# Attention kernel with layernorm: the leaky-relu buffer is folded into a per-block maximum with a computed mask shift, and all adjacency masks are made by ScalarE ahead of use

A Trainium2 kernel in raw Bass, reviewed for correctness before it was run.

## The reference

~~~python
import numpy as np
import jax
import jax.numpy as jnp
def _softmax(x, axis=-1):
    return jax.nn.softmax(x, axis=axis)
def _gelu(x):
    return jax.nn.gelu(x, approximate=True)
def _silu(x):
    return jax.nn.silu(x)
def _sigmoid(x):
    return jax.nn.sigmoid(x)
def _layernorm(x, axis=-1, eps=1e-05):
    m = jnp.mean(x, axis=axis, keepdims=True)
    v = jnp.var(x, axis=axis, keepdims=True)
    return (x - m) / jnp.sqrt(v + eps)
def _scatter_add(tgt, idx, src, axis=0):
    return tgt.at[idx].add(src)
def _segment_sum(src, seg, n):
    return jax.ops.segment_sum(src, seg, n)
kernel_name = 'mk_adj_resnorm_d1_adj_r2_fb9445'
def setup_inputs(seed: int=0):
    np.random.seed(seed)
    _w = jnp.asarray
    def _rec_inputs():
        import jax
        import jax.numpy as jnp
        _gk = jax.random.key(seed)
        x = -9.806e-05 + 1 * jax.random.normal(jax.random.fold_in(_gk, 1), (4096, 64), jnp.float32)
        _w = (1.0 + jnp.arange(4096, dtype=jnp.float32)) ** (-0.5)
        _w = _w / _w.mean()
        _pij = jnp.clip(0.000488281 * _w[:, None] * _w[None, :], 0.0, 1.0)
        _a = jax.random.uniform(jax.random.fold_in(_gk, 2), (4096, 4096)) < _pij
        adj = _a.astype(jnp.int32)
        return (x, adj)
    x, adj = _rec_inputs()
    def _L0_gnn_setup():
        import jax, jax.numpy as jnp
        import numpy as np
        ALPHA = 0.2
        NEG_BIG = -9000000000000000.0
        key = jax.random.key(seed)
        k1, k2, k3, k4, k5 = jax.random.split(key, 5)
        N, M, F_in, F_out = (4096, 4096, 64, 64)
        item_embs = jax.random.normal(k1, (N, F_in), dtype=jnp.float32)
        entity_embs = jax.random.normal(k2, (M, F_in), dtype=jnp.float32)
        adj = jax.random.randint(k3, (N, M), 0, 2, dtype=jnp.int32)
        W = jax.random.normal(k4, (F_in, F_out), dtype=jnp.float32)
        a = jax.random.normal(k5, (2 * F_out, 1), dtype=jnp.float32)
        return {'item_embs': item_embs, 'entity_embs': entity_embs, 'adj': adj, 'W': W, 'a': a}
    _L0_gnn_all = _L0_gnn_setup()
    _L0_gnn_in = {k: v for k, v in _L0_gnn_all.items() if k in ('entity_embs', 'W', 'a')}
    del _L0_gnn_all
    return {'x': x, 'adj': adj, 'L0_gnn_entity_embs': _L0_gnn_in['entity_embs'], 'L0_gnn_W': _L0_gnn_in['W'], 'L0_gnn_a': _L0_gnn_in['a']}
def reference(x, adj, L0_gnn_entity_embs, L0_gnn_W, L0_gnn_a):
    import jax
    import jax.numpy as jnp
    def _L0_gnn_ref(item_embs, entity_embs, adj, W, a):
        import jax, jax.numpy as jnp
        import numpy as np
        ALPHA = 0.2
        NEG_BIG = -9000000000000000.0
        F_out = W.shape[1]
        Wh = item_embs @ W
        We = entity_embs @ W
        a1 = a[:F_out, 0]
        a2 = a[F_out:, 0]
        scores = (Wh @ a1)[:, None] + (We @ a2)[None, :]
        e = jnp.where(scores > 0, scores, ALPHA * scores)
        e = jnp.where(adj > 0, e, NEG_BIG)
        attention = jax.nn.softmax(e, axis=1)
        entity_emb_weighted = attention @ entity_embs
        h_prime = entity_emb_weighted + item_embs
        return jax.nn.elu(h_prime)
    x = _layernorm(x + _L0_gnn_ref(x, L0_gnn_entity_embs, adj, L0_gnn_W, L0_gnn_a), axis=-1)
    return x
_drawn_inputs = setup_inputs
def setup_inputs(seed=0):
    import zlib
    import numpy as np
    out = dict(_drawn_inputs(seed))
    spreads = {}
    factors = {}
    for name, (base, spread) in spreads.items():
        noise = np.random.default_rng([zlib.crc32(name.encode()), seed]).standard_normal(out[name].shape)
        drawn = base * np.exp(spread * noise) if base else spread * noise
        out[name] = jnp.asarray(drawn.astype(out[name].dtype))
    for name, factor in factors.items():
        out[name] = (out[name] * factor).astype(out[name].dtype)
    return out
~~~

## The kernel before

This version passed the check below.

~~~python
import numpy as np
import concourse.bass as bass
from concourse import mybir
from contextlib import ExitStack
P = 128
N, M, F = 4096, 4096, 64
SIZES = (5, 8, 8, 7, 4)
T = max(SIZES)
NG = len(SIZES)
TILE0 = [sum(SIZES[:g]) for g in range(NG)]
NT = N // P
NB = M // P
H = M // 2
HB = NB // 2
HALVES = [(g, f, t) for g in range(NG) for f in range(2) for t in range(SIZES[g])]
RING = 26
AHEAD = 4
SLOTS = 5
PARTS = 6
SUM_BLOCKS = 7
FIRST_BY_ACT = 5
LEAKY_AHEAD = 3
ACC_AT = LEAKY_AHEAD + 1
SUMS_AT = 8
ELU_AT = 16
TURNED = 4
LEAKY_EACH = 4
LAG = 3
FA = F + 1
ALPHA = 0.2
BIG = 8192.0
EPS = 1e-5
def attention_layernorm(nc, x, adj, ent_blocks, turned_in, weights_in, out):
    fp32, bf16 = mybir.dt.float32, mybir.dt.bfloat16
    ALU, ACT, AX = mybir.AluOpType, mybir.ActivationFunctionType, mybir.AxisListType
    def rows(a, g):
        part = a[P * TILE0[g]:P * (TILE0[g] + SIZES[g]), :]
        return part.rearrange("(p t) m -> p t m", p=P)
    ctx = ExitStack()
    with ctx:
        def sb(name, shape, dt):
            return ctx.enter_context(nc.sbuf_tensor(name, shape, dt))
        def sem(name):
            return ctx.enter_context(nc.semaphore(name))
        mask = sb("mask", [P, RING, H], bf16)
        qn = sb("qn", [P, M], bf16)
        found = sb("found", [P, H], bf16)
        pb = sb("pb", [P, N], fp32)
        ent_sb = sb("ent_sb", [P, NB, FA], fp32)
        x_sb = sb("x_sb", [P, T, F], fp32)
        leaky = sb("leaky", [P, SLOTS, P * T], fp32)
        wts = sb("wts", [P, SLOTS, P * T], fp32)
        diag = sb("diag", [P, 2, T, P], bf16)
        ident = sb("ident", [P, P], bf16)
        w_sb = sb("w_sb", [F, 2 * F + 2], fp32)
        a_rep = sb("a_rep", [F, 2, P], fp32)
        wa_rep = sb("wa_rep", [P, 2, P], fp32)
        wa2_row = sb("wa2_row", [P, F], fp32)
        onesf = sb("onesf", [P, P], fp32)
        identf = sb("identf", [P, P], fp32)
        acc_sb = sb("acc_sb", [FA, P * T], fp32)
        qcol = sb("qcol", [P, NB], fp32)
        q_hi = sb("q_hi", [P, NB], fp32)
        q_lo = sb("q_lo", [P, NB], fp32)
        pcol = sb("pcol", [P, NT], fp32)
        qm = sb("qm", [P, 2], fp32)
        qg = sb("qg", [P, 2], fp32)
        margin = sb("margin", [P, 1], fp32)
        qabs = sb("qabs", [P, 1], fp32)
        qrange = sb("qrange", [P, 1], fp32)
        qmin_neg = sb("qmin_neg", [P, 1], fp32)
        qmin = sb("qmin", [P, 1], fp32)
        qinv = sb("qinv", [P, 1], fp32)
        qoff = sb("qoff", [P, 1], fp32)
        top = sb("top", [P, 2, NT], fp32)
        empty = sb("empty", [P, NT], fp32)
        st = sb("st", [P, 4, T], fp32)
        ent_sum = sb("ent_sum", [P, FA], fp32)
        h = sb("h", [P, T, FA], fp32)
        e = sb("e", [P, T, F], fp32)
        y = sb("y", [P, T, F], fp32)
        total = sb("total", [P, T], fp32)
        minus1 = sb("minus1", [P, T], fp32)
        mean = sb("mean", [P, T], fp32)
        var = sb("var", [P, T], fp32)
        rstd = sb("rstd", [P, T], fp32)
        mhalf = sb("mhalf", [P, T], fp32)
        y_out = sb("y_out", [P, T, F], fp32)
        ent_wa2 = wts[:, 0:2, :].rearrange("p s (b f) -> p (s b) f", f=F)
        turned = mask[:, RING - TURNED:RING, :].rearrange("p t m -> p (t m)").bitcast(fp32)
        X = [ctx.enter_context(nc.psum_tensor(f"X{i}", [P, P * T], fp32)) for i in range(3)]
        acc = [ctx.enter_context(nc.psum_tensor(f"acc{i}", [P, 512], fp32)) for i in range(2)]
        bank = [X[i][:, 512 * k:512 * k + 512] for i in range(3) for k in range(2)] + [a[:, :] for a in acc]
        w_in = sem("w_in")
        cols_in = [sem(f"cols_in{k}") for k in range(2)]
        ent_in = sem("ent_in")
        adj_in = [sem(f"adj_in{i}") for i in range(AHEAD)]
        x_in = sem("x_in")
        out_done = sem("out_done")
        ident_done = sem("ident_done")
        const_done = sem("const_done")
        wa_zero = sem("wa_zero")
        wa_mm = sem("wa_mm")
        wa_done = sem("wa_done")
        rep_done = sem("rep_done")
        qcol_step = sem("qcol_step")
        qmax_done = sem("qmax_done")
        q_all = sem("q_all")
        q_step = sem("q_step")
        q_parts = sem("q_parts")
        scale_done = sem("scale_done")
        q_mm = sem("q_mm")
        p_mm = sem("p_mm")
        q_lo_rows = sem("q_lo_rows")
        q_hi_rows = sem("q_hi_rows")
        p_rows = sem("p_rows")
        pcol_mm = sem("pcol_mm")
        pcol_done = sem("pcol_done")
        sum_mm = sem("sum_mm")
        sum_done = sem("sum_done")
        top_done = sem("top_done")
        dve_mask_done = sem("dve_mask_done")
        act_mask_done = sem("act_mask_done")
        st_step = sem("st_step")
        diag_done = sem("diag_done")
        x_done = sem("x_done")
        leaky_done = sem("leaky_done")
        leaky_dve_done = sem("leaky_dve_done")
        z_done = sem("z_done")
        w_done = sem("w_done")
        w_used = sem("w_used")
        acc_free = sem("acc_free")
        sums_done = sem("sums_done")
        sums_free = sem("sums_free")
        ep_step = sem("ep_step")
        att_done = sem("att_done")
        elu_step = sem("elu_step")
        elu_done = sem("elu_done")
        y_done = sem("y_done")
        last_step = sem("last_step")
        last_att_done = sem("last_att_done")
        last_elu_done = sem("last_elu_done")
        last_var_done = sem("last_var_done")
        last_rstd_done = sem("last_rstd_done")
        last_done = sem("last_done")
        block = ctx.enter_context(nc.Block())
        SUMS = LAG + 3
        passes = []
        for g in range(NG):
            passes += [(g, b) for b in range(SUMS)] + [(g - 1, None)] * (g > 0) + [(g, b) for b in range(SUMS, NB)]
        passes.append((NG - 1, None))
        place = {at: n for n, at in enumerate(passes)}
        def slot(g, b):
            return X[place[g, b] % len(X)]
        def searched(g, b):
            return 0 if g + 1 == NG else -(-(b + 1) * 2 * SIZES[g + 1] // NB)
        qneg = top[:, 0, 0:NB]
        def sums_at(t):
            return slice(512 * (t // 4) + FA * (t % 4), 512 * (t // 4) + FA * (t % 4) + FA)
        def cols(g):
            return P * SIZES[g]
        def acc_parts(g):
            return [(a, min(512, cols(g) - 512 * a)) for a in range(-(-cols(g) // 512))]
        def by_act(n):
            g = HALVES[n][0]
            if g == 0:
                return n >= FIRST_BY_ACT
            if g == 1:
                return n % 2 == 1
            return g < NG - 1 and n % 4 == 3
        def leaky_by_dve(g, b):
            return g == NG - 1 or g == NG - 2 and b % LEAKY_EACH == LEAKY_EACH - 1
        def leaky_of(dve_ones, g, b):
            return sum(leaky_by_dve(k // NB, k % NB) == dve_ones for k in range(NB * g + b + 1))
        def masks_of(act_ones, n):
            return sum(by_act(m) == act_ones for m in range(n + 1))
        def mask_made(engine, n):
            engine.wait_ge(act_mask_done if by_act(n) else dve_mask_done, masks_of(by_act(n), n))
        def blocks_before(n):
            g, f, _ = HALVES[n]
            return NB * g + HB * (f + 1)
        def halves_before(g):
            return 2 * TILE0[g]
        @block.sync
        def _(sp):
            sp.dma_start(w_sb[:, :], weights_in).then_inc(w_in, 16)
            sp.dma_start(ent_sb[:, :, 0:F], ent_blocks).then_inc(ent_in, 16)
            for k in range(2):
                sp.dma_start(turned[:, H * k:H * k + H], turned_in[:, H * k:H * k + H]).then_inc(cols_in[k], 16)
            sp.dma_start(x_sb[:, 0:SIZES[0], :], rows(x, 0)).then_inc(x_in, 16)
            for g in range(NG):
                if g < NG - 1:
                    sp.wait_ge(y_done, g + 1)
                else:
                    sp.wait_ge(last_done, 1)
                sp.dma_start(rows(out, g), y_out[:, 0:SIZES[g], :]).then_inc(out_done, 16)
                if g + 1 < NG:
                    sp.dma_start(x_sb[:, 0:SIZES[g + 1], :], rows(x, g + 1)).then_inc(x_in, 16)
            sp.wait_ge(out_done, 16 * NG)
        @block.gpsimd
        def _(pool):
            pool.memset(ident[:, :], 0.0).then_inc(ident_done, 1)
            pool.memset(identf[:, :], 0.0).then_inc(ident_done, 1)
            pool.memset(minus1[:, :], -1.0).then_inc(ident_done, 1)
            pool.wait_ge(ident_done, 3)
            pool.affine_select(out=identf[:, :], in_=identf[:, :], compare_op=ALU.not_equal, fill=1.0,
                               base=0, pattern=[[-1, P]], channel_multiplier=1).then_inc(ident_done, 1)
            pool.affine_select(out=ident[:, :], in_=ident[:, :], compare_op=ALU.not_equal, fill=1.0,
                               base=0, pattern=[[-1, P]], channel_multiplier=1).then_inc(ident_done, 1)
            def load(n):
                g, f, t = HALVES[n]
                if n == RING - TURNED:
                    pool.wait_ge(pcol_mm, 2)
                if n >= RING and (n == RING or blocks_before(n - RING) != blocks_before(n - RING - 1)):
                    pool.wait_ge(x_done, blocks_before(n - RING))
                if n >= AHEAD:
                    mask_made(pool, n - AHEAD)
                pool.dma_start(mask[:, n % RING, :], rows(adj, g)[:, t, H * f:H * f + H]).then_inc(adj_in[n % AHEAD], 16)
            chained = [0]
            def chain(ins):
                chained[0] += 1
                ins.then_inc(ep_step, 1)
                pool.wait_ge(ep_step, chained[0])
            def add_up(to_sum, src, n):
                width = F // 2
                while width:
                    to = e[:, 0:n, 0:width] if width > 1 else to_sum[:, 0:n].unsqueeze(2)
                    chain(pool.tensor_tensor(to, src[:, 0:n, 0:width], src[:, 0:n, width:2 * width], ALU.add))
                    src, width = e, width // 2
            def finish(g, part):
                n = SIZES[g]
                y_g, e_g, x_gr = y[:, 0:n, :], e[:, 0:n, :], x_sb[:, 0:n, :]
                small = lambda a: a[:, 0:n]
                spread = lambda a: a[:, 0:n].unsqueeze(2).to_broadcast([P, n, F])
                if part == 0:
                    h_g, none = h[:, 0:n, 0:F], empty[:, TILE0[g]:TILE0[g] + n]
                    pool.wait_ge(diag_done, g + 1)
                    pool.wait_ge(sum_done, 1)
                    chain(pool.tensor_tensor(e_g, ent_sum[:, 0:F].unsqueeze(1).to_broadcast([P, n, F]),
                                             none.unsqueeze(2).to_broadcast([P, n, F]), ALU.mult))
                    chain(pool.tensor_scalar(small(total), none, float(M), 0.0, ALU.mult, ALU.add))
                    pool.wait_ge(sums_free, g + 1)
                    chain(pool.tensor_tensor(small(total).unsqueeze(2), small(total).unsqueeze(2), h[:, 0:n, F:FA], ALU.add))
                    chain(pool.tensor_tensor(h_g, h_g, e_g, ALU.add))
                    pool.wait_ge(x_in, 16 * (g + 1))
                    chain(pool.tensor_tensor(small(total), small(total), small(minus1), ALU.pow))
                    chain(pool.tensor_tensor(y_g, h_g, spread(total), ALU.mult))
                    pool.tensor_tensor(y_g, y_g, x_gr, ALU.add).then_inc(att_done, 1)
                elif part == 1:
                    pool.wait_ge(elu_done, g + 1)
                    chain(pool.tensor_tensor(y_g, y_g, e_g, ALU.add))
                    chain(pool.tensor_tensor(y_g, y_g, x_gr, ALU.add))
                elif part == 2:
                    add_up(mean, y, n)
                    chain(pool.tensor_scalar(small(mean), small(mean), 1.0 / F, 0.0, ALU.mult, ALU.add))
                elif part == 3:
                    chain(pool.tensor_tensor(y_g, y_g, spread(mean), ALU.subtract))
                    chain(pool.tensor_tensor(e_g, y_g, y_g, ALU.mult))
                elif part == 4:
                    add_up(var, e, n)
                    chain(pool.tensor_scalar(small(var), small(var), 1.0 / F, EPS, ALU.mult, ALU.add))
                    chain(pool.tensor_tensor(small(rstd), small(var), small(mhalf), ALU.pow))
                else:
                    if g >= 1:
                        pool.wait_ge(out_done, 16 * g)
                    pool.tensor_tensor(y_out[:, 0:n, :], y_g, spread(rstd), ALU.mult).then_inc(y_done, 1)
            pool.wait_ge(w_in, 16)
            pool.wait_ge(ent_in, 16)
            for n in range(AHEAD):
                load(n)
            pool.wait_ge(qmax_done, 2)
            pool.partition_all_reduce(qg[:, :], qm[:, :], P, bass.bass_isa.ReduceOp.max).then_inc(q_all, 1)
            parts = []
            for g in range(NG - 1):
                first = halves_before(g + 2) + searched(g + 1, SUMS) - 1 + AHEAD if g + 2 < NG else len(HALVES)
                parts += [(first + (part and part + 1), g, part) for part in range(PARTS)]
            for n in range(AHEAD, len(HALVES)):
                load(n)
                while parts[0][0] == n:
                    finish(*parts.pop(0)[1:])
            for _, g, part in parts:
                finish(g, part)
            n = SIZES[NG - 1]
            pool.wait_ge(last_var_done, 1)
            pool.tensor_tensor(rstd[:, 0:n], var[:, 0:n], mhalf[:, 0:n], ALU.pow).then_inc(last_rstd_done, 1)
        @block.scalar
        def _(act):
            act.wait_ge(const_done, 2)
            act.activation(rstd[:, :], mhalf[:, :], ACT.Exp)
            act.wait_ge(scale_done, 1)
            for c in range(4, 8):
                act.wait_ge(q_mm, c + 1)
                act.activation(qn[:, 512 * c:512 * c + 512], bank[c], ACT.Identity, bias=qoff[:, :],
                               scale=qinv[:, :]).then_inc(q_hi_rows, 1)
            for c in range(8):
                act.wait_ge(p_mm, c + 1)
                act.activation(pb[:, 512 * c:512 * c + 512], bank[c], ACT.Copy,
                               scale=1 - ALPHA).then_inc(p_rows, 1)
            act.wait_ge(p_rows, 8)
            act.wait_ge(q_parts, 1)
            def signs(n):
                part = mask[:, n % RING, :]
                act.wait_ge(adj_in[n % AHEAD], 16 * (n // AHEAD + 1))
                act.activation(part, part, ACT.Sign).then_inc(act_mask_done, 1)
            def weights(g, b):
                part = wts[:, (NB * g + b) % SLOTS, 0:cols(g)]
                act.wait_ge(z_done, NB * g + b + 1)
                act.activation(part, part, ACT.Exp, bias=q_lo[:, b:b + 1]).then_inc(w_done, 1)
            def relus(g, b):
                act.activation(leaky[:, (NB * g + b) % SLOTS, 0:cols(g)], pb[:, P * TILE0[g]:P * TILE0[g] + cols(g)],
                               ACT.Relu, bias=q_hi[:, b:b + 1]).then_inc(leaky_done, 1)
            def elu(g):
                y_g, e_g = y[:, 0:SIZES[g], :], e[:, 0:SIZES[g], :]
                act.wait_ge(att_done, g + 1)
                act.activation(e_g, y_g, ACT.Relu, scale=-1.0).then_inc(elu_step, 1)
                act.wait_ge(elu_step, 2 * g + 1)
                act.activation(e_g, e_g, ACT.Exp, scale=-1.0).then_inc(elu_step, 1)
                act.activation(y_g, y_g, ACT.Relu)
                act.wait_ge(elu_step, 2 * g + 2)
                act.activation(e_g, e_g, ACT.Copy, bias=-1.0).then_inc(elu_done, 1)
            def take_acc(g):
                act.wait_ge(w_used, NB * g + NB)
                if g:
                    act.wait_ge(sums_done, g)
                for a, n in acc_parts(g):
                    ins = act.activation(acc_sb[:, 512 * a:512 * a + n], acc[a][0:FA, 0:n], ACT.Copy)
                ins.then_inc(acc_free, 1)
            def take_sums(g):
                act.wait_ge(sums_done, g + 1)
                for k in range(0, SIZES[g], 4):
                    n = min(4, SIZES[g] - k)
                    ins = act.activation(h[:, k:k + n, :].rearrange("p t f -> p (t f)"),
                                         slot(g, None)[:, 128 * k:128 * k + FA * n], ACT.Copy)
                ins.then_inc(sums_free, 1)
            for n in range(halves_before(1)):
                if by_act(n):
                    signs(n)
            for g in range(NG):
                for b in range(NB):
                    if g and b == ACC_AT:
                        take_acc(g - 1)
                    if g and b == SUMS_AT:
                        take_sums(g - 1)
                    if g and b == ELU_AT:
                        elu(g - 1)
                    for n in range(searched(g, b - 1), searched(g, b)):
                        if by_act(halves_before(g + 1) + n):
                            signs(halves_before(g + 1) + n)
                    if b >= LEAKY_AHEAD:
                        weights(g, b - LEAKY_AHEAD)
                    elif g:
                        weights(g - 1, NB + b - LEAKY_AHEAD)
                    if not leaky_by_dve(g, b):
                        relus(g, b)
            for b in range(NB - LEAKY_AHEAD, NB):
                weights(NG - 1, b)
            take_acc(NG - 1)
            act.wait_ge(last_att_done, 1)
            e_last = e[:, 0:SIZES[NG - 1], :]
            act.activation(e_last, e_last, ACT.Exp).then_inc(last_elu_done, 1)
        @block.vector
        def _(dve):
            def clamp(n):
                part = mask[:, n % RING, :]
                dve.wait_ge(adj_in[n % AHEAD], 16 * (n // AHEAD + 1))
                dve.tensor_scalar(part, part, 1.0, 0.0, ALU.min, ALU.max).then_inc(dve_mask_done, 1)
            dve.memset(onesf[:, :], 1.0).then_inc(const_done, 1)
            dve.memset(mhalf[:, :], -0.5).then_inc(const_done, 1)
            dve.memset(wa_rep[:, :, :], 0.0).then_inc(wa_zero, 1)
            dve.memset(ent_sb[:, :, F:FA], 1.0).then_inc(const_done, 1)
            dve.wait_ge(const_done, 1)
            dve.wait_ge(w_in, 16)
            dve.tensor_tensor(a_rep[:, :, :], onesf[0:F, :].unsqueeze(1).to_broadcast([F, 2, P]),
                              w_sb[:, 2 * F:2 * F + 2].unsqueeze(2).to_broadcast([F, 2, P]), ALU.mult).then_inc(rep_done, 1)
            dve.wait_ge(wa_mm, 1)
            dve.wait_ge(wa_zero, 1)
            dve.tensor_copy(wa_rep[0:F, 0, :], bank[0][0:F, P:2 * P]).then_inc(wa_done, 1)
            dve.tensor_copy(wa_rep[F:2 * F, 1, :], bank[0][F:2 * F, 0:P]).then_inc(wa_done, 1)
            dve.tensor_copy(wa2_row[:, :], bank[0][:, 2 * P:2 * P + F]).then_inc(wa_done, 1)
            dve.wait_ge(wa_done, 3)
            dve.wait_ge(ent_in, 16)
            dve.tensor_tensor(ent_wa2[:, :, :], ent_sb[:, :, 0:F], wa2_row[:, :].unsqueeze(1).to_broadcast([P, NB, F]),
                              ALU.mult).then_inc(qcol_step, 1)
            dve.wait_ge(qcol_step, 1)
            dve.tensor_reduce(qcol[:, :], ent_wa2[:, :, :], AX.X, ALU.add).then_inc(qcol_step, 1)
            dve.wait_ge(qcol_step, 2)
            dve.tensor_reduce(qm[:, 0:1], qcol[:, :], AX.X, ALU.max).then_inc(qmax_done, 1)
            dve.tensor_scalar(qneg, qcol[:, :], -1.0, None, ALU.mult).then_inc(q_step, 1)
            dve.wait_ge(q_step, 1)
            dve.tensor_reduce(qm[:, 1:2], qneg, AX.X, ALU.max).then_inc(qmax_done, 1)
            dve.tensor_scalar(q_hi[:, :], qcol[:, :], 1 - ALPHA, None, ALU.mult)
            dve.tensor_scalar(q_lo[:, :], qcol[:, :], ALPHA, None, ALU.mult).then_inc(q_parts, 1)
            dve.wait_ge(q_all, 1)
            dve.tensor_tensor(qabs[:, :], qg[:, 0:1], qg[:, 1:2], ALU.max)
            dve.tensor_tensor(qrange[:, :], qg[:, 0:1], qg[:, 1:2], ALU.add).then_inc(q_step, 1)
            dve.wait_ge(q_step, 2)
            dve.tensor_scalar(margin[:, :], qrange[:, :], 0.01, 1e-6, ALU.mult, ALU.add).then_inc(q_step, 1)
            dve.wait_ge(q_step, 3)
            dve.scalar_tensor_tensor(margin[:, :], qabs[:, :], 1e-4, margin[:, :], ALU.mult, ALU.add).then_inc(q_step, 1)
            dve.wait_ge(q_step, 4)
            dve.tensor_tensor(qmin_neg[:, :], qg[:, 1:2], margin[:, :], ALU.add)
            dve.scalar_tensor_tensor(qrange[:, :], margin[:, :], 2.0, qrange[:, :], ALU.mult, ALU.add).then_inc(q_step, 1)
            dve.wait_ge(q_step, 5)
            dve.reciprocal(qinv[:, :], qrange[:, :]).then_inc(q_step, 1)
            dve.tensor_scalar(qmin[:, :], qmin_neg[:, :], -1.0, None, ALU.mult)
            dve.wait_ge(q_step, 6)
            dve.tensor_tensor(qoff[:, :], qmin_neg[:, :], qinv[:, :], ALU.mult).then_inc(scale_done, 1)
            clamp(0)
            for i in range(2):
                dve.wait_ge(q_mm, 2 * i + 2)
                dve.tensor_scalar(qn[:, 1024 * i:1024 * i + 1024], X[i][:, :], qmin_neg[:, :], qinv[:, :], ALU.add,
                                  ALU.mult).then_inc(q_lo_rows, 1)
            dve.wait_ge(q_lo_rows, 2)
            def search(n):
                if n + 1 < len(HALVES) and not by_act(n + 1):
                    clamp(n + 1)
                g, f, t = HALVES[n]
                mask_made(dve, n)
                if n:
                    dve.wait_ge(top_done, n)
                dve.tensor_tensor_reduce(out=found[:, :], in0=mask[:, n % RING, :], in1=qn[:, H * f:H * f + H],
                                         scale=1.0, scalar=0.0, op0=ALU.mult, op1=ALU.max,
                                         accum_out=top[:, f, TILE0[g] + t:TILE0[g] + t + 1]).then_inc(top_done, 1)
            def make_diag(g):
                m = SIZES[g]
                s = slice(TILE0[g], TILE0[g] + m)
                n = 6 * g
                dve.wait_ge(top_done, halves_before(g) + 2 * m)
                dve.tensor_tensor(st[:, 3, 0:m], top[:, 0, s], top[:, 1, s], ALU.max).then_inc(st_step, 1)
                dve.wait_ge(st_step, n + 1)
                dve.tensor_scalar(empty[:, s], st[:, 3, 0:m], 0.0, None, ALU.is_le)
                dve.tensor_scalar(st[:, 0, 0:m], st[:, 3, 0:m], qrange[:, :], qmin[:, :], ALU.mult, ALU.add).then_inc(st_step, 1)
                dve.wait_ge(st_step, n + 2)
                dve.tensor_tensor(st[:, 1, 0:m], st[:, 0, 0:m], pcol[:, s], ALU.add).then_inc(st_step, 1)
                dve.wait_ge(st_step, n + 3)
                dve.tensor_scalar(st[:, 2, 0:m], st[:, 1, 0:m], 0.0, 1 - ALPHA, ALU.max, ALU.mult).then_inc(st_step, 1)
                dve.wait_ge(st_step, n + 4)
                dve.scalar_tensor_tensor(st[:, 2, 0:m], st[:, 0, 0:m], ALPHA, st[:, 2, 0:m], ALU.mult, ALU.add).then_inc(st_step, 1)
                dve.wait_ge(st_step, n + 5)
                dve.tensor_scalar(st[:, 3, 0:m], st[:, 2, 0:m], -1.0, BIG, ALU.mult, ALU.add).then_inc(st_step, 1)
                dve.wait_ge(st_step, n + 6)
                dve.tensor_tensor(diag[:, g % 2, 0:m], ident[:, :].unsqueeze(1).to_broadcast([P, m, P]),
                                  st[:, 3, 0:m].unsqueeze(2).to_broadcast([P, m, P]), ALU.mult).then_inc(diag_done, 1)
            def leaky_dve(g, b):
                dve.wait_ge(z_done, NB * g + b - SLOTS + 1)
                dve.tensor_scalar(leaky[:, (NB * g + b) % SLOTS, 0:cols(g)], pb[:, P * TILE0[g]:P * TILE0[g] + cols(g)],
                                  q_hi[:, b:b + 1], 0.0, ALU.add, ALU.max).then_inc(leaky_dve_done, 1)
            def exponents(g, b):
                i, n = NB * g + b, cols(g)
                if i >= SLOTS:
                    dve.wait_ge(w_used, i - SLOTS + 1)
                dve.wait_ge(x_done, i + 1)
                mine = leaky_by_dve(g, b)
                dve.wait_ge(leaky_dve_done if mine else leaky_done, leaky_of(mine, g, b))
                dve.scalar_tensor_tensor(wts[:, i % SLOTS, 0:n], slot(g, b)[:, 0:n], -BIG, leaky[:, i % SLOTS, 0:n],
                                         ALU.add, ALU.add).then_inc(z_done, 1)
            def finish_last():
                g, n = NG - 1, SIZES[NG - 1]
                y_g, e_g, x_gr = y[:, 0:n, :], e[:, 0:n, :], x_sb[:, 0:n, :]
                spread = lambda a: a[:, 0:n].unsqueeze(2).to_broadcast([P, n, F])
                chained = [0]
                def chain(ins):
                    chained[0] += 1
                    ins.then_inc(last_step, 1)
                    dve.wait_ge(last_step, chained[0])
                dve.wait_ge(y_done, g)
                dve.wait_ge(sums_done, g + 1)
                for t in range(n):
                    row = TILE0[g] + t
                    ins = dve.scalar_tensor_tensor(h[:, t, :], ent_sum[:, :], empty[:, row:row + 1],
                                                   slot(g, None)[:, sums_at(t)], ALU.mult, ALU.add)
                chain(ins)
                chain(dve.reciprocal(total[:, 0:n], h[:, 0:n, F]))
                dve.wait_ge(x_in, 16 * (g + 1))
                chain(dve.tensor_tensor(y_g, h[:, 0:n, 0:F], spread(total), ALU.mult))
                chain(dve.tensor_tensor(y_g, y_g, x_gr, ALU.add))
                dve.tensor_scalar(e_g, y_g, 0.0, None, ALU.min).then_inc(last_att_done, 1)
                chain(dve.scalar_tensor_tensor(y_g, y_g, 0.0, x_gr, ALU.max, ALU.add))
                dve.wait_ge(last_elu_done, 1)
                chain(dve.scalar_tensor_tensor(y_g, e_g, -1.0, y_g, ALU.add, ALU.add))
                chain(dve.tensor_reduce(mean[:, 0:n], y_g, AX.X, ALU.add))
                chain(dve.scalar_tensor_tensor(y_g, spread(mean), -1.0 / F, y_g, ALU.mult, ALU.add))
                chain(dve.tensor_tensor(e_g, y_g, y_g, ALU.mult))
                chain(dve.tensor_reduce(var[:, 0:n], e_g, AX.X, ALU.add))
                dve.tensor_scalar(var[:, 0:n], var[:, 0:n], 1.0 / F, EPS, ALU.mult, ALU.add).then_inc(last_var_done, 1)
                dve.wait_ge(last_rstd_done, 1)
                dve.wait_ge(out_done, 16 * g)
                dve.tensor_tensor(y_out[:, 0:n, :], y_g, spread(rstd), ALU.mult).then_inc(last_done, 1)
            def supertile(g):
                if leaky_by_dve(g, 0):
                    leaky_dve(g, 0)
                for b in range(NB):
                    for n in range(searched(g, b - 1), searched(g, b)):
                        search(halves_before(g + 1) + n)
                        if n == 2 * SIZES[g + 1] - 1:
                            make_diag(g + 1)
                    if b + 1 < NB and leaky_by_dve(g, b + 1):
                        leaky_dve(g, b + 1)
                    exponents(g, b)
            for n in range(2 * SIZES[0]):
                if n == SIZES[0]:
                    dve.wait_ge(q_hi_rows, 4)
                search(n)
            dve.wait_ge(pcol_mm, 1)
            dve.tensor_copy(pcol[:, 0:SIZES[0]], acc[0][:, 512 - NT:512 - NT + SIZES[0]]).then_inc(pcol_done, 1)
            dve.wait_ge(pcol_done, 1)
            make_diag(0)
            dve.wait_ge(pcol_mm, 2)
            dve.tensor_copy(pcol[:, SIZES[0]:NT], acc[1][:, 512 - NT + SIZES[0]:512]).then_inc(pcol_done, 1)
            dve.wait_ge(sum_mm, 1)
            dve.tensor_reduce(ent_sum[:, :], acc[1][:, 0:FA * SUM_BLOCKS].rearrange("p (b f) -> p f b", f=FA),
                              AX.X, ALU.add).then_inc(sum_done, 1)
            for g in range(NG):
                supertile(g)
            finish_last()
        @block.tensor
        def _(pe):
            pe.wait_ge(w_in, 16)
            pe.wait_ge(rep_done, 1)
            pe.matmul(bank[0][:, 0:2 * P], w_sb[:, 0:2 * F], a_rep[:, :, :].rearrange("f k m -> f (k m)"),
                      start=True, stop=True)
            pe.matmul(bank[0][:, 2 * P:2 * P + F], a_rep[:, 1, :], w_sb[:, 0:F], start=True, stop=True).then_inc(wa_mm, 1)
            pe.wait_ge(wa_done, 3)
            for c in range(8):
                if c % 4 == 0:
                    pe.wait_ge(cols_in[c // 4], 16)
                pe.matmul(bank[c], wa_rep[:, 0, :], turned[:, 512 * c:512 * c + 512], start=True, stop=True).then_inc(q_mm, 1)
            for c in range(8):
                if c < 4:
                    pe.wait_ge(q_lo_rows, c // 2 + 1)
                else:
                    pe.wait_ge(q_hi_rows, c - 3)
                pe.matmul(bank[c], wa_rep[:, 1, :], turned[:, 512 * c:512 * c + 512], start=True, stop=True).then_inc(p_mm, 1)
            def p_cols(a, first, last):
                for t in range(first, last):
                    ins = pe.matmul(acc[a][:, 512 - NT + t:512 - NT + t + 1], turned[:, P * t:P * t + P],
                                    wa_rep[:, 1, 0:1], start=True, stop=True)
                ins.then_inc(pcol_mm, 1)
            pe.wait_ge(p_rows, 7)
            p_cols(0, 0, SIZES[0])
            pe.wait_ge(p_rows, 8)
            pe.wait_ge(ent_in, 16)
            pe.wait_ge(const_done, 3)
            for b in range(0, NB, SUM_BLOCKS):
                k = min(SUM_BLOCKS, NB - b)
                ins = pe.matmul(acc[1][:, 0:FA * k], onesf[:, :], ent_sb[:, b:b + k, :].rearrange("p b f -> p (b f)"),
                                start=(b == 0), stop=(b + k >= NB))
            ins.then_inc(sum_mm, 1)
            p_cols(1, SIZES[0], NT)
            pe.wait_ge(pcol_done, 1)
            pe.wait_ge(ident_done, 5)
            def slot_free(g, b):
                n = place[g, b] - len(X)
                if n >= 0:
                    before, block = passes[n]
                    if block is None:
                        pe.wait_ge(sums_free, before + 1)
                    else:
                        pe.wait_ge(z_done, NB * before + block + 1)
            def turn(g, b):
                first = halves_before(g) + SIZES[g] * (b // HB)
                slot_free(g, b)
                for t in range(SIZES[g]):
                    ins = pe.matmul(slot(g, b)[:, P * t:P * t + P],
                                    mask[:, (first + t) % RING, P * (b % HB):P * (b % HB) + P],
                                    diag[:, g % 2, t, :], start=True, stop=True)
                ins.then_inc(x_done, 1)
            def weigh(g, b):
                i = NB * g + b
                pe.wait_ge(w_done, i + 1)
                if g and b == 0:
                    pe.wait_ge(acc_free, g)
                for a, n in acc_parts(g):
                    ins = pe.matmul(acc[a][0:FA, 0:n], ent_sb[:, b, :], wts[:, i % SLOTS, 512 * a:512 * a + n],
                                    start=(b == 0), stop=(b == NB - 1))
                ins.then_inc(w_used, 1)
            def turn_back(g):
                pe.wait_ge(acc_free, g + 1)
                slot_free(g, None)
                for t in range(SIZES[g]):
                    ins = pe.transpose(slot(g, None)[:, sums_at(t)],
                                       acc_sb[:, P * t:P * t + P], identf[0:FA, 0:FA])
                ins.then_inc(sums_done, 1)
            for g in range(NG):
                pe.wait_ge(diag_done, g + 1)
                for b in range(NB):
                    turn(g, b)
                    if g and b == SUMS - 1:
                        turn_back(g - 1)
                    if b >= LAG:
                        weigh(g, b - LAG)
                    elif g:
                        weigh(g - 1, NB + b - LAG)
            for b in range(NB - LAG, NB):
                weigh(NG - 1, b)
            turn_back(NG - 1)
def kernel(x, adj, L0_gnn_entity_embs, L0_gnn_W, L0_gnn_a):
    import concourse.bacc as bacc
    from concourse.bass_utils import run_bass_kernel_spmd
    x, adj, ent = np.asarray(x), np.asarray(adj), np.asarray(L0_gnn_entity_embs)
    w, a = np.asarray(L0_gnn_W), np.asarray(L0_gnn_a)
    parts = [x[P * a:P * (a + n)].reshape(P, n, F).transpose(2, 1, 0).reshape(F, P * n) for a, n in zip(TILE0, SIZES)]
    xT = np.concatenate(parts, axis=1)
    ent_blocks = ent.reshape(NB, P, F).transpose(1, 0, 2)
    turned_in = np.concatenate([ent.T, xT], axis=0)
    weights_in = np.concatenate([w.T, w.T, a.reshape(2, F).T], axis=1)
    arrays = {"x": x, "adj": adj, "ent_blocks": ent_blocks, "turned_in": turned_in, "weights_in": weights_in}
    arrays = {k: np.ascontiguousarray(v) for k, v in arrays.items()}
    nc = bacc.Bacc("TRN2", target_bir_lowering=False, num_devices=1)
    args = {k: nc.dram_tensor(f"{k}_dram", v.shape, mybir.dt.from_np(v.dtype), kind="ExternalInput").ap()
            for k, v in arrays.items()}
    out = nc.dram_tensor("out_dram", (N, F), mybir.dt.float32, kind="ExternalOutput").ap()
    attention_layernorm(nc, **args, out=out)
    r = run_bass_kernel_spmd(nc, [{f"{k}_dram": v for k, v in arrays.items()}], core_ids=[0])
    return r.results[0]["out_dram"]
~~~

## The change

The separate `leaky` tile is removed. VectorE computes `max(pb, q_bend) + X` in one pass, using max(0.8p, -0.8q) = relu(0.8(p+q)) - 0.8q, and the Exp bias `q_bias` restores the q term. The constant 8192 mask offset becomes a data-dependent `shift`, found from the largest p and q plus a clearance of 120, so that masked exponents underflow to zero. With the relu passes gone, ScalarE makes every 0/1 mask itself, two block steps ahead of the search, and weights each block without the old lag of three.

~~~diff
--- before.py
+++ after.py
@@ -17,19 +17,17 @@
 AHEAD = 4
 SLOTS = 5
 PARTS = 6
 SUM_BLOCKS = 7
-FIRST_BY_ACT = 5
-LEAKY_AHEAD = 3
-ACC_AT = LEAKY_AHEAD + 1
+SIGNS_AHEAD = 2
+ACC_AT = 3
 SUMS_AT = 8
 ELU_AT = 16
 TURNED = 4
-LEAKY_EACH = 4
 LAG = 3
 FA = F + 1
 ALPHA = 0.2
-BIG = 8192.0
+CLEAR = 120.0
 EPS = 1e-5
 def attention_layernorm(nc, x, adj, ent_blocks, turned_in, weights_in, out):
     fp32, bf16 = mybir.dt.float32, mybir.dt.bfloat16
     ALU, ACT, AX = mybir.AluOpType, mybir.ActivationFunctionType, mybir.AxisListType
@@ -47,9 +45,8 @@
         found = sb("found", [P, H], bf16)
         pb = sb("pb", [P, N], fp32)
         ent_sb = sb("ent_sb", [P, NB, FA], fp32)
         x_sb = sb("x_sb", [P, T, F], fp32)
-        leaky = sb("leaky", [P, SLOTS, P * T], fp32)
         wts = sb("wts", [P, SLOTS, P * T], fp32)
         diag = sb("diag", [P, 2, T, P], bf16)
         ident = sb("ident", [P, P], bf16)
         w_sb = sb("w_sb", [F, 2 * F + 2], fp32)
@@ -59,10 +56,14 @@
         onesf = sb("onesf", [P, P], fp32)
         identf = sb("identf", [P, P], fp32)
         acc_sb = sb("acc_sb", [FA, P * T], fp32)
         qcol = sb("qcol", [P, NB], fp32)
-        q_hi = sb("q_hi", [P, NB], fp32)
-        q_lo = sb("q_lo", [P, NB], fp32)
+        q_bend = sb("q_bend", [P, NB], fp32)
+        q_bias = sb("q_bias", [P, NB], fp32)
+        p_top = sb("p_top", [P, 1], fp32)
+        p_all = sb("p_all", [P, 1], fp32)
+        reach = sb("reach", [P, 1], fp32)
+        shift = sb("shift", [P, 1], fp32)
         pcol = sb("pcol", [P, NT], fp32)
         qm = sb("qm", [P, 2], fp32)
         qg = sb("qg", [P, 2], fp32)
         margin = sb("margin", [P, 1], fp32)
@@ -106,9 +107,8 @@
         qcol_step = sem("qcol_step")
         qmax_done = sem("qmax_done")
         q_all = sem("q_all")
         q_step = sem("q_step")
-        q_parts = sem("q_parts")
         scale_done = sem("scale_done")
         q_mm = sem("q_mm")
         p_mm = sem("p_mm")
         q_lo_rows = sem("q_lo_rows")
@@ -118,15 +118,18 @@
         pcol_done = sem("pcol_done")
         sum_mm = sem("sum_mm")
         sum_done = sem("sum_done")
         top_done = sem("top_done")
-        dve_mask_done = sem("dve_mask_done")
-        act_mask_done = sem("act_mask_done")
+        mask_done = sem("mask_done")
+        p_top_done = sem("p_top_done")
+        p_top_mm = sem("p_top_mm")
+        p_all_done = sem("p_all_done")
+        p_all_mm = sem("p_all_mm")
+        shift_step = sem("shift_step")
+        bias_done = sem("bias_done")
         st_step = sem("st_step")
         diag_done = sem("diag_done")
         x_done = sem("x_done")
-        leaky_done = sem("leaky_done")
-        leaky_dve_done = sem("leaky_dve_done")
         z_done = sem("z_done")
         w_done = sem("w_done")
         w_used = sem("w_used")
         acc_free = sem("acc_free")
@@ -160,28 +163,19 @@
         def cols(g):
             return P * SIZES[g]
         def acc_parts(g):
             return [(a, min(512, cols(g) - 512 * a)) for a in range(-(-cols(g) // 512))]
-        def by_act(n):
-            g = HALVES[n][0]
-            if g == 0:
-                return n >= FIRST_BY_ACT
-            if g == 1:
-                return n % 2 == 1
-            return g < NG - 1 and n % 4 == 3
-        def leaky_by_dve(g, b):
-            return g == NG - 1 or g == NG - 2 and b % LEAKY_EACH == LEAKY_EACH - 1
-        def leaky_of(dve_ones, g, b):
-            return sum(leaky_by_dve(k // NB, k % NB) == dve_ones for k in range(NB * g + b + 1))
-        def masks_of(act_ones, n):
-            return sum(by_act(m) == act_ones for m in range(n + 1))
+        steps = [(g, b) for g in range(NG) for b in range(NB)]
+        def searched_by(i):
+            g, b = steps[min(i, len(steps) - 1)]
+            return halves_before(min(g + 1, NG)) + searched(g, b)
         def mask_made(engine, n):
-            engine.wait_ge(act_mask_done if by_act(n) else dve_mask_done, masks_of(by_act(n), n))
+            engine.wait_ge(mask_done, n + 1)
         def blocks_before(n):
             g, f, _ = HALVES[n]
             return NB * g + HB * (f + 1)
         def halves_before(g):
-            return 2 * TILE0[g]
+            return 2 * sum(SIZES[:g])
         @block.sync
         def _(sp):
             sp.dma_start(w_sb[:, :], weights_in).then_inc(w_in, 16)
             sp.dma_start(ent_sb[:, :, 0:F], ent_blocks).then_inc(ent_in, 16)
@@ -286,30 +280,38 @@
         @block.scalar
         def _(act):
             act.wait_ge(const_done, 2)
             act.activation(rstd[:, :], mhalf[:, :], ACT.Exp)
+            def signs(n):
+                part = mask[:, n % RING, :]
+                act.wait_ge(adj_in[n % AHEAD], 16 * (n // AHEAD + 1))
+                act.activation(part, part, ACT.Sign).then_inc(mask_done, 1)
+            def p_row(c):
+                act.wait_ge(p_mm, c + 1)
+                act.activation(pb[:, 512 * c:512 * c + 512], bank[c], ACT.Copy,
+                               scale=1 - ALPHA).then_inc(p_rows, 1)
+            for n in range(3):
+                signs(n)
             act.wait_ge(scale_done, 1)
             for c in range(4, 8):
                 act.wait_ge(q_mm, c + 1)
                 act.activation(qn[:, 512 * c:512 * c + 512], bank[c], ACT.Identity, bias=qoff[:, :],
                                scale=qinv[:, :]).then_inc(q_hi_rows, 1)
-            for c in range(8):
-                act.wait_ge(p_mm, c + 1)
-                act.activation(pb[:, 512 * c:512 * c + 512], bank[c], ACT.Copy,
-                               scale=1 - ALPHA).then_inc(p_rows, 1)
-            act.wait_ge(p_rows, 8)
-            act.wait_ge(q_parts, 1)
-            def signs(n):
-                part = mask[:, n % RING, :]
-                act.wait_ge(adj_in[n % AHEAD], 16 * (n // AHEAD + 1))
-                act.activation(part, part, ACT.Sign).then_inc(act_mask_done, 1)
+            for c in range(3):
+                p_row(c)
+            signs(3)
+            for c in range(3, 5):
+                p_row(c)
+            signs(4)
+            for c in range(5, 8):
+                p_row(c)
+            for n in range(5, searched_by(SIGNS_AHEAD - 1)):
+                signs(n)
+            act.wait_ge(bias_done, 1)
             def weights(g, b):
                 part = wts[:, (NB * g + b) % SLOTS, 0:cols(g)]
                 act.wait_ge(z_done, NB * g + b + 1)
-                act.activation(part, part, ACT.Exp, bias=q_lo[:, b:b + 1]).then_inc(w_done, 1)
-            def relus(g, b):
-                act.activation(leaky[:, (NB * g + b) % SLOTS, 0:cols(g)], pb[:, P * TILE0[g]:P * TILE0[g] + cols(g)],
-                               ACT.Relu, bias=q_hi[:, b:b + 1]).then_inc(leaky_done, 1)
+                act.activation(part, part, ACT.Exp, bias=q_bias[:, b:b + 1]).then_inc(w_done, 1)
             def elu(g):
                 y_g, e_g = y[:, 0:SIZES[g], :], e[:, 0:SIZES[g], :]
                 act.wait_ge(att_done, g + 1)
                 act.activation(e_g, y_g, ACT.Relu, scale=-1.0).then_inc(elu_step, 1)
@@ -331,40 +333,24 @@
                     n = min(4, SIZES[g] - k)
                     ins = act.activation(h[:, k:k + n, :].rearrange("p t f -> p (t f)"),
                                          slot(g, None)[:, 128 * k:128 * k + FA * n], ACT.Copy)
                 ins.then_inc(sums_free, 1)
-            for n in range(halves_before(1)):
-                if by_act(n):
+            for i, (g, b) in enumerate(steps):
+                for n in range(searched_by(i + SIGNS_AHEAD - 1), searched_by(i + SIGNS_AHEAD)):
                     signs(n)
-            for g in range(NG):
-                for b in range(NB):
-                    if g and b == ACC_AT:
-                        take_acc(g - 1)
-                    if g and b == SUMS_AT:
-                        take_sums(g - 1)
-                    if g and b == ELU_AT:
-                        elu(g - 1)
-                    for n in range(searched(g, b - 1), searched(g, b)):
-                        if by_act(halves_before(g + 1) + n):
-                            signs(halves_before(g + 1) + n)
-                    if b >= LEAKY_AHEAD:
-                        weights(g, b - LEAKY_AHEAD)
-                    elif g:
-                        weights(g - 1, NB + b - LEAKY_AHEAD)
-                    if not leaky_by_dve(g, b):
-                        relus(g, b)
-            for b in range(NB - LEAKY_AHEAD, NB):
-                weights(NG - 1, b)
+                if g and b == ACC_AT:
+                    take_acc(g - 1)
+                if g and b == SUMS_AT:
+                    take_sums(g - 1)
+                if g and b == ELU_AT:
+                    elu(g - 1)
+                weights(g, b)
             take_acc(NG - 1)
             act.wait_ge(last_att_done, 1)
             e_last = e[:, 0:SIZES[NG - 1], :]
             act.activation(e_last, e_last, ACT.Exp).then_inc(last_elu_done, 1)
         @block.vector
         def _(dve):
-            def clamp(n):
-                part = mask[:, n % RING, :]
-                dve.wait_ge(adj_in[n % AHEAD], 16 * (n // AHEAD + 1))
-                dve.tensor_scalar(part, part, 1.0, 0.0, ALU.min, ALU.max).then_inc(dve_mask_done, 1)
             dve.memset(onesf[:, :], 1.0).then_inc(const_done, 1)
             dve.memset(mhalf[:, :], -0.5).then_inc(const_done, 1)
             dve.memset(wa_rep[:, :, :], 0.0).then_inc(wa_zero, 1)
             dve.memset(ent_sb[:, :, F:FA], 1.0).then_inc(const_done, 1)
@@ -387,10 +373,9 @@
             dve.tensor_reduce(qm[:, 0:1], qcol[:, :], AX.X, ALU.max).then_inc(qmax_done, 1)
             dve.tensor_scalar(qneg, qcol[:, :], -1.0, None, ALU.mult).then_inc(q_step, 1)
             dve.wait_ge(q_step, 1)
             dve.tensor_reduce(qm[:, 1:2], qneg, AX.X, ALU.max).then_inc(qmax_done, 1)
-            dve.tensor_scalar(q_hi[:, :], qcol[:, :], 1 - ALPHA, None, ALU.mult)
-            dve.tensor_scalar(q_lo[:, :], qcol[:, :], ALPHA, None, ALU.mult).then_inc(q_parts, 1)
+            dve.tensor_scalar(q_bend[:, :], qcol[:, :], ALPHA - 1, None, ALU.mult)
             dve.wait_ge(q_all, 1)
             dve.tensor_tensor(qabs[:, :], qg[:, 0:1], qg[:, 1:2], ALU.max)
             dve.tensor_tensor(qrange[:, :], qg[:, 0:1], qg[:, 1:2], ALU.add).then_inc(q_step, 1)
             dve.wait_ge(q_step, 2)
@@ -404,17 +389,14 @@
             dve.reciprocal(qinv[:, :], qrange[:, :]).then_inc(q_step, 1)
             dve.tensor_scalar(qmin[:, :], qmin_neg[:, :], -1.0, None, ALU.mult)
             dve.wait_ge(q_step, 6)
             dve.tensor_tensor(qoff[:, :], qmin_neg[:, :], qinv[:, :], ALU.mult).then_inc(scale_done, 1)
-            clamp(0)
             for i in range(2):
                 dve.wait_ge(q_mm, 2 * i + 2)
                 dve.tensor_scalar(qn[:, 1024 * i:1024 * i + 1024], X[i][:, :], qmin_neg[:, :], qinv[:, :], ALU.add,
                                   ALU.mult).then_inc(q_lo_rows, 1)
             dve.wait_ge(q_lo_rows, 2)
             def search(n):
-                if n + 1 < len(HALVES) and not by_act(n + 1):
-                    clamp(n + 1)
                 g, f, t = HALVES[n]
                 mask_made(dve, n)
                 if n:
                     dve.wait_ge(top_done, n)
@@ -436,25 +418,19 @@
                 dve.tensor_scalar(st[:, 2, 0:m], st[:, 1, 0:m], 0.0, 1 - ALPHA, ALU.max, ALU.mult).then_inc(st_step, 1)
                 dve.wait_ge(st_step, n + 4)
                 dve.scalar_tensor_tensor(st[:, 2, 0:m], st[:, 0, 0:m], ALPHA, st[:, 2, 0:m], ALU.mult, ALU.add).then_inc(st_step, 1)
                 dve.wait_ge(st_step, n + 5)
-                dve.tensor_scalar(st[:, 3, 0:m], st[:, 2, 0:m], -1.0, BIG, ALU.mult, ALU.add).then_inc(st_step, 1)
+                dve.tensor_scalar(st[:, 3, 0:m], st[:, 2, 0:m], -1.0, shift[:, :], ALU.mult, ALU.add).then_inc(st_step, 1)
                 dve.wait_ge(st_step, n + 6)
                 dve.tensor_tensor(diag[:, g % 2, 0:m], ident[:, :].unsqueeze(1).to_broadcast([P, m, P]),
                                   st[:, 3, 0:m].unsqueeze(2).to_broadcast([P, m, P]), ALU.mult).then_inc(diag_done, 1)
-            def leaky_dve(g, b):
-                dve.wait_ge(z_done, NB * g + b - SLOTS + 1)
-                dve.tensor_scalar(leaky[:, (NB * g + b) % SLOTS, 0:cols(g)], pb[:, P * TILE0[g]:P * TILE0[g] + cols(g)],
-                                  q_hi[:, b:b + 1], 0.0, ALU.add, ALU.max).then_inc(leaky_dve_done, 1)
             def exponents(g, b):
                 i, n = NB * g + b, cols(g)
                 if i >= SLOTS:
                     dve.wait_ge(w_used, i - SLOTS + 1)
                 dve.wait_ge(x_done, i + 1)
-                mine = leaky_by_dve(g, b)
-                dve.wait_ge(leaky_dve_done if mine else leaky_done, leaky_of(mine, g, b))
-                dve.scalar_tensor_tensor(wts[:, i % SLOTS, 0:n], slot(g, b)[:, 0:n], -BIG, leaky[:, i % SLOTS, 0:n],
-                                         ALU.add, ALU.add).then_inc(z_done, 1)
+                dve.scalar_tensor_tensor(wts[:, i % SLOTS, 0:n], pb[:, P * TILE0[g]:P * TILE0[g] + n], q_bend[:, b:b + 1],
+                                         slot(g, b)[:, 0:n], ALU.max, ALU.add).then_inc(z_done, 1)
             def finish_last():
                 g, n = NG - 1, SIZES[NG - 1]
                 y_g, e_g, x_gr = y[:, 0:n, :], e[:, 0:n, :], x_sb[:, 0:n, :]
                 spread = lambda a: a[:, 0:n].unsqueeze(2).to_broadcast([P, n, F])
@@ -486,31 +462,46 @@
                 dve.wait_ge(last_rstd_done, 1)
                 dve.wait_ge(out_done, 16 * g)
                 dve.tensor_tensor(y_out[:, 0:n, :], y_g, spread(rstd), ALU.mult).then_inc(last_done, 1)
             def supertile(g):
-                if leaky_by_dve(g, 0):
-                    leaky_dve(g, 0)
                 for b in range(NB):
                     for n in range(searched(g, b - 1), searched(g, b)):
                         search(halves_before(g + 1) + n)
                         if n == 2 * SIZES[g + 1] - 1:
                             make_diag(g + 1)
-                    if b + 1 < NB and leaky_by_dve(g, b + 1):
-                        leaky_dve(g, b + 1)
                     exponents(g, b)
-            for n in range(2 * SIZES[0]):
+            def p_columns():
+                dve.wait_ge(pcol_mm, 2)
+                dve.tensor_copy(pcol[:, 0:SIZES[0]], acc[0][:, 512 - NT:512 - NT + SIZES[0]]).then_inc(pcol_done, 1)
+                dve.tensor_copy(pcol[:, SIZES[0]:NT], acc[1][:, 512 - NT + SIZES[0]:512]).then_inc(pcol_done, 1)
+                dve.wait_ge(pcol_done, 2)
+                dve.tensor_reduce(p_top[:, :], pcol[:, :], AX.X, ALU.max).then_inc(p_top_done, 1)
+            def p_highest():
+                dve.wait_ge(p_top_mm, 1)
+                dve.tensor_reduce(p_all[0:1, :], X[2][0:1, 0:P], AX.X, ALU.max).then_inc(p_all_done, 1)
+            def find_shift():
+                dve.wait_ge(p_all_mm, 1)
+                dve.tensor_scalar(reach[:, :], X[2][:, P:P + 1], qg[:, 0:1], 0.0, ALU.add, ALU.max).then_inc(shift_step, 1)
+                dve.tensor_scalar(shift[:, :], qg[:, 0:1], ALPHA, CLEAR, ALU.mult, ALU.add).then_inc(shift_step, 1)
+                dve.wait_ge(shift_step, 2)
+                dve.scalar_tensor_tensor(shift[:, :], reach[:, :], 1 - ALPHA, shift[:, :], ALU.mult, ALU.add).then_inc(shift_step, 1)
+                dve.wait_ge(shift_step, 3)
+                dve.tensor_scalar(q_bias[:, :], qcol[:, :], shift[:, :], None, ALU.subtract).then_inc(bias_done, 1)
+            first = 2 * SIZES[0]
+            for n in range(first):
                 if n == SIZES[0]:
                     dve.wait_ge(q_hi_rows, 4)
                 search(n)
-            dve.wait_ge(pcol_mm, 1)
-            dve.tensor_copy(pcol[:, 0:SIZES[0]], acc[0][:, 512 - NT:512 - NT + SIZES[0]]).then_inc(pcol_done, 1)
-            dve.wait_ge(pcol_done, 1)
+                if n == first - 3:
+                    p_columns()
+                if n == first - 2:
+                    p_highest()
+            find_shift()
             make_diag(0)
-            dve.wait_ge(pcol_mm, 2)
-            dve.tensor_copy(pcol[:, SIZES[0]:NT], acc[1][:, 512 - NT + SIZES[0]:512]).then_inc(pcol_done, 1)
             dve.wait_ge(sum_mm, 1)
             dve.tensor_reduce(ent_sum[:, :], acc[1][:, 0:FA * SUM_BLOCKS].rearrange("p (b f) -> p f b", f=FA),
                               AX.X, ALU.add).then_inc(sum_done, 1)
+            dve.wait_ge(p_rows, 8)
             for g in range(NG):
                 supertile(g)
             finish_last()
         @block.tensor
@@ -546,10 +537,13 @@
                 ins = pe.matmul(acc[1][:, 0:FA * k], onesf[:, :], ent_sb[:, b:b + k, :].rearrange("p b f -> p (b f)"),
                                 start=(b == 0), stop=(b + k >= NB))
             ins.then_inc(sum_mm, 1)
             p_cols(1, SIZES[0], NT)
-            pe.wait_ge(pcol_done, 1)
             pe.wait_ge(ident_done, 5)
+            pe.wait_ge(p_top_done, 1)
+            pe.matmul(X[2][0:1, 0:P], p_top[:, :], identf[:, :], start=True, stop=True).then_inc(p_top_mm, 1)
+            pe.wait_ge(p_all_done, 1)
+            pe.matmul(X[2][:, P:P + 1], onesf[0:1, :], p_all[0:1, :], start=True, stop=True).then_inc(p_all_mm, 1)
             def slot_free(g, b):
                 n = place[g, b] - len(X)
                 if n >= 0:
                     before, block = passes[n]
~~~

## The check

The check is the build for the chip, then a run in the instruction-level simulator with its race detector on. The run must end, and the outputs must be finite and agree with the reference within bounds. The ways it can end:

A. it passes
B. a data race: two accesses to the same memory (SBUF, PSUM or DRAM) that nothing orders, a PSUM bank conflict among them
C. a semaphore race: a wait that different increments can meet, or an increment or clear that is not ordered with a wait and can change what the wait sees
D. deadlock or hang: instructions wait on each other for ever, whether the build finds the cycle, the simulator stops, or the run times out
E. NaN or inf turns up in an output or on the way
F. wrong values: finite, but they differ from the reference by more than the check allows
G. a read of memory that was never written or still holds another tile's data, or an access out of bounds
H. the build refuses the kernel: no space, an operand or instruction that the hardware rules do not allow, or a check of the builder such as low-precision accumulation
I. the chip stops the program with an error

## The review, before the run

**Order of the new preamble.** VectorE runs `p_columns()` after search 7, `p_highest()` after search 8 and `find_shift()` after search 9.
- `p_columns` waits `pcol_mm` 2. PE reaches that through `p_rows` 8, which needs ScalarE and the q rows but no search.
- ScalarE's signs 0 to 2 come before `scale_done`. They need only loads 0 to 2, which the pool issues before `partition_all_reduce`. No cycle.

**X[2] as scratch.**
- PE writes `X[2][0:1, 0:P]` only after `p_rows` 8, so `p_row(4)` has finished reading that bank.
- VectorE reads the row before `p_all_done`, and PE waits for that before the second matmul.
- `turn(0, 2)` has no `slot_free` wait. It sits behind `diag_done` 1, which follows the `reach` read through `shift_step`.
- Shapes are [128,1]ᵀ·[128,128] → [1,128] and [1,128]ᵀ·[1,1] → [128,1]. Only row 0 of `p_all` is written, and only that row is read.

**acc banks.** PE no longer waits `pcol_done`. Its next write there is `weigh(0, 0)`, behind `w_done` 1 and `z_done` 1. VectorE issues that exponent after the `pcol` copies and the `ent_sum` reduction. Safe.

**pb, q_bend, q_bias.**
- `dve.wait_ge(p_rows, 8)` covers `pb`.
- `q_bend` has no increment of its own. Later VectorE instructions increment `q_step` and are waited on, as with the old `q_hi`.
- `q_bias` is covered by `bias_done`. `make_diag` reads `shift` after `shift_step` 3.

**mask_done.** ScalarE alone increments it, with n in order. The ranges run 0–2, 3, 4, 5–10 (`searched_by(1)` = 11), then contiguous ranges to 64. `halves_before(NG)` is now legal and gives 64. Each adj_in lane is reloaded only after the mask of n-4 is done.

**Lookahead against the ring and the pool.** This deserves the least trust. ScalarE blocks on signs two steps early, while the pool interleaves `finish` parts that wait on ScalarE.
- Ring waits: loads 31, 36, 44, 52 and 60 need `x_done` 32, 48, 64, 80 and 96. Their signs are issued at steps 40, 50, 66, 84 and 110, where `x_done` can already have reached the step number.
- Part 0 waits `sums_free`, given at b=8, and stands behind loads 33, 49 and 61. By then signs need at most 31, 46 and 58.
- Part 1 waits `elu_done`, given at b=16, and stands behind loads 35, 51 and 63. By then signs need at most 35, 50 and 60. The first is exactly tight but holds, since load 35 is issued before that part.

**PE against ScalarE.**
- `turn(g, 8)` waits `sums_free`, which ScalarE gives at b=8 after `weights(g, 7)`. That needs `turn(g, 7)` and `w_used` up to `weigh(g, 2)`, both earlier in PE order.
- `take_acc` at b=3 waits `weigh(g-1, 31)`, which PE issues after `turn(g, 2)`. `weigh(g, 0)` follows and waits `acc_free`.
- `exponents(g, 5)` is the first to need `weigh(g, 0)`. No cycle.

**Other buffers in flight.** Each `wts` slot is rewritten after `w_used` i-4. A mask slot is reloaded after `x_done`, which also implies its search. `h`, `e` and `y` keep their earlier chains.

**Numerics.**
- p and q have a spread near 64 and maxima near 230, so `shift` is around 540.
- Masked exponents are 0.8·relu(p+q) + 0.2q - shift ≤ -120. fp32 exp vanishes below about -104, so 16 remains for rounding.
- The bf16 `diag` holds values of hundreds, with error up to about 2. It is constant along a row and cancels in the softmax.
- fp32 sums near 700 cost under 1e-4 in the exponent.
- Empty rows still get zero weights and the `ent_sum` path.

**Build rules.** `scalar_tensor_tensor` has one PSUM input, from partition 0. `tensor_scalar` with an immediate and then a pointer scalar is ordinary. SBUF use falls by 20 KiB per partition, and about 58 semaphores are used. No removed name is still referenced.

A 87%, B 3%, C 1%, D 4%, E 1%, F 2%, G 0.5%, H 1%, I 0.5%

Forecast: A

## The result

The version passed the check. It also gave the right result on a Trainium2 chip.

## Why

The result is a pass and a right result on the chip. No earlier try and no run with a part left out is shown, so what follows is read from the code. Each slip named below is not run.

**Lookahead of the mask signs.** ScalarE now makes every mask two block steps ahead, and the pool places `finish` parts that wait on ScalarE between the loads.
- Part 1 of group 0 runs after `load(35)` and waits `elu_done` 1. Everything from `load(36)` on stands behind it in pool order.
- ScalarE reaches `elu(0)` at g=1, b=16, which is step 48. `searched_by(50)` is 26 + 10 = 36, so the signs up to that point end at 35.
- Mask 36 is first signed at step 50. There `load(36)` also needs `x_done` 48, and `weights` of step 49 has already implied `x_done` 50.
- With `SIGNS_AHEAD = 4`, `searched_by(52)` is 37. `signs(36)` would then stand before `elu(0)` in ScalarE's code and wait for `load(36)`. That load stands behind part 1, which waits for `elu(0)`, so both would stop. A lookahead of 3 still ends at 35 there.

**The turned-back sums.** The slot three places before `turn(g, 8)` is the sums pass, so PE waits `sums_free`. ScalarE gives it at `SUMS_AT = 8`, just before `weights(g, 8)`. Weights used to lag by three steps and now do not lag, so no slack is left. With 9, `weights(g, 8)` would stand before `take_sums`. It needs the turn that waits for `take_sums`, which is a deadlock.

**X[2] as scratch.** PE waits `p_rows` 8 before the first small matmul, so ScalarE has finished reading that bank. `pe.wait_ge(p_all_done, 1)` keeps the second matmul out of the bank while VectorE reduces row 0. Without that wait the two could meet in one bank, and the second matmul could read `p_all` before it is written.

`place[0, 2]` is 2, so `slot_free` gives no wait for `turn(0, 2)`. What orders it is `pe.wait_ge(diag_done, g + 1)`. VectorE issues `find_shift()` before `make_diag(0)`, and reads the column of `X[2]` into `reach` before it waits `shift_step` 2. With those two calls swapped, `make_diag(0)` would read an unwritten `shift`.

**The accumulator banks.** PE dropped its wait on `pcol_done`. Its next write there is `weigh(0, 0)`, behind `w_done` 1 and so `z_done` 1. VectorE issues that exponent after the `pcol` copies and the `ent_sum` reduction.

**pb.** VectorE is now its reader, with `dve.wait_ge(p_rows, 8)`. The order also follows through `pcol_mm` 2, which PE raises after its own wait for `p_rows` 8.

**Counts.** ScalarE alone raises `mask_done`, over contiguous ranges 0–2, 3, 4, 5–10 and then on to 63, so `n + 1` means mask n. `searched_by` asks for `halves_before(5)`. The old `2 * TILE0[g]` would index past five entries, which is why the sum form is needed.

**Numerics.** Since max(0.8p, -0.8q) + q = 0.8·relu(p+q) + 0.2q, the exponent of a masked entry is that value minus `shift`. `shift` is its maximum over all p and q plus 120, so masked exponents are at most about -120, below the fp32 range of exp. For an edge, `shift` cancels except for fp32 rounding of the sums and the bf16 rounding of `diag`. The bf16 rounding is one number per item row and divides out of the softmax.

The evidence does not settle how much slack is left in time, whether the version is faster, or how it behaves on inputs with a much larger spread.

## On a chip

A simulator pass by itself leaves open whether Exp at exponents of -120 and lower gives zero on the chip. The chip run gave the right result, so for these inputs the masked weights were at least close enough to zero; it shows nothing for other inputs.

## The review in hindsight

The forecast was right. The step that decided it was counting ScalarE's signs against the pool's loads and parts: "The first is exactly tight but holds, since load 35 is issued before that part." The closings for X[2], the accumulator banks and `mask_done` also agree with the code.

There are two small gaps. The list of ring waits starts at load 31 and leaves out load 26, which needs `x_done` 16. It is harmless, because mask 26 is first signed at step 30. The review also closes `turn(g, 8)` against `take_sums` without saying that removing the lag of the weights took away all slack there: `SUMS_AT = 9` would deadlock by the same reasoning.

## What to carry to other kernels

When an engine's work is moved earlier or its lag is removed, recount every wait that the same engine later satisfies: write down the last item it asks for before each such point, and the last item its supplier issues before blocking on that point. When a buffer serves as scratch before a loop, check what orders the loop's first uses, since a slot wait that looks back some places gives nothing on the first trips. When a wait is dropped, find the later chain that still orders the same pair.
